# A change to a kernel

A Trainium2 kernel in raw Bass. Each change is traced through the code before it is run; then its result is given, and at the end why.

## The inputs

From the reference program:

~~~python
kernel_name = 'mk_gnn_resnorm_d2_gnn_r8_e5a633'
~~~

The reference program's inputs, by name, type and shape:

~~~text
x: float32 [6250, 256]
src: int32 [100000]
dst: int32 [100000]
L0_gnn_weight: float32 [512, 256]
L0_gnn_bias: float32 [256]
L1_gnn_W_gc: float32 [256, 256]
L1_gnn_b_gc: float32 [256]
L1_gnn_W_res: float32 [256, 256]
L1_gnn_b_res: float32 [256]
L1_gnn_Wg: float32 [256, 64]
L1_gnn_bg: float32 [64]
L1_gnn_w1: float32 [64, 256, 512]
L1_gnn_b1: float32 [64, 512]
L1_gnn_w2: float32 [64, 512, 256]
L1_gnn_b2: float32 [64, 256]
L1_gnn_gamma: float32 [256]
L1_gnn_beta: float32 [256]
~~~

## The kernel

This version passes the check below. Parts that the changes do not touch are left out, as marked.

~~~python
from contextlib import ExitStack
import concourse.bass as bass
from concourse import mybir
F32 = mybir.dt.float32
BF16 = mybir.dt.bfloat16
I32 = mybir.dt.int32
I16 = mybir.dt.int16
U8 = mybir.dt.uint8
F16 = mybir.dt.float16
U32 = mybir.dt.uint32
ALU = mybir.AluOpType
ACT = mybir.ActivationFunctionType
AX = mybir.AxisListType.X
P = 128
QUAD = 4
# ... lines 16 to 18 left out
WINS = GROUP // QUAD
SPAN = 16
PANELS = P // SPAN
# ... lines 22 to 40 left out
def wait_count(eng, sem, count):
    if not isinstance(count, int) or count > 0:
        eng.wait_ge(sem, count)
def dense_plan():
    first, tile = [], 0
    for m, n in PANEL_TILES:
        first.append(tile)
        tile += m * n
    groups, used = [], [0, 0, 0]
    for counts in GROUP_PANELS:
        units, slot = [], 0
        for kind, n in enumerate(counts):
            m = PANEL_TILES[kind][0]
            for _ in range(0, n, max(1, QUAD // m)):
                for u in range(max(1, m // QUAD)):
                    t = first[kind] + m * used[kind] + QUAD * u
# ... lines 57 to 77 left out
def gnn_kernel(nc, x, src, dst, w0, bias0, w_gc, b_gc, w_res, b_res, w_gate, b_gate,
               w1, b1, w2, b2, gamma, beta, out):
    N, D = x.shape
    EDGES = src.shape[0]
    NE, _, H = w1.shape
    DC = D // P
# ... lines 84 to 95 left out
    CODES = SPAN * NT
# ... lines 97 to 105 left out
    first_unit, first_panel, first_code = [], [], []
    u = p = 0
    for units in units_at:
        first_unit.append(u)
        first_panel.append(p)
        u += len(units)
        p += sum(last for unit in units for _, _, _, _, last in unit[2])
    NU, NPAN = u, p
    panels_by = [PANELS * (w + 1) for w in range(ND)]
    assert NU * QUAD == TD and NPAN == PANELS * ND
# ... lines 116 to 120 left out
    for L in range(2):
# ... lines 122 to 124 left out
        for st in range(ST + 1):
# ... lines 126 to 144 left out
    SLOTS = NE * CAP
    MAXBLK = NE + ASSIGN // P
    BL = -(-(MAXBLK + 8) // 8) * 8
    h_d = nc.dram_tensor("h_scratch", (NT * P, D), F32).ap()
    x2_d = nc.dram_tensor("x2_scratch", (NT * P, D), F32).ap()
    y_d = nc.dram_tensor("y_scratch", (YROWS, D), F32).ap()
    y01_d = nc.dram_tensor("y01_scratch", (NT * P, D), F32).ap()
    slot_d = nc.dram_tensor("slot_scratch", (SLOTS + P, 1), I32).ap()
    with ExitStack() as ctx:
        def sb(name, shape, dt):
            return ctx.enter_context(nc.sbuf_tensor(name, shape, dt))
        def sem(name):
            return ctx.enter_context(nc.semaphore(name))
        acc = sb("acc", [P, DC, ACCW], F32)
        X = sb("X", [P, NT, D], F32)
        Y = sb("Y", [P, NT, D], F32)
        idx_t = sb("idx_t", [P, ET], I32)
        rel_t = sb("rel_t", [P, ET - TD], BF16)
        code_t = sb("code_t", [P, TD], F32)
        codes3 = sb("codes", [P, 3, CODES], BF16)
        iota_code = sb("iota_code", [P, CODES], F16)
        far_t = sb("far_t", [P, ET], I16)
        lohi_t = sb("lohi_t", [P, 4, ET], U8)
        win_row = sb("win_row", [1, NWIN - QROW0 + NPAN], I32)
        gath = sb("gath", [P, 2, GROUP, D], F32)
        onehot = sb("onehot", [P, 2, GROUP, WIN], F32)
        oh_lo = sb("oh_lo", [P, 2, 2, 4, P], BF16)
        oh_hi = sb("oh_hi", [P, 2, 2, 4, NT], BF16)
        xs = sb("xs", [P, D], F32)
        xT = sb("xT", [P, DC, P], F32)
        w0_s = sb("w0_s", [P, 2 * DC, D], F32)
        wg_s = sb("wg_s", [P, DC, NE], F32)
        ident = sb("ident", [P, P], F32)
        iota_w = sb("iota_w", [P, WIN], F32)
        iota_lo = sb("iota_lo", [P, P], BF16)
        iota_hi = sb("iota_hi", [P, NT], BF16)
        bias_s = sb("bias_s", [P, D], F32)
        bias2_s = sb("bias2_s", [P, D], F32)
        ys = bias2_s
        zero_s = sb("zero_s", [P, D], F32)
        bg_s = sb("bg_s", [P, NE], F32)
        rdeg = sb("rdeg", [P, 6, NT], F32)
        DEG_IN, DEG_OUT, R_IN, RS_IN, RS_OUT, TMP = range(6)
        flag_s = sb("flag_s", [1, 1], I32)
        small = sb("small", [P, 8], F32)
        ones_f = sb("ones_f", [P, P], F32)
        ids_t = sb("ids_t", [P, NT, 2], I32)
        vals_t = sb("vals_t", [P, NT, 2], F32)
        blk_n = sb("blk_n", [1, 1], I32)
        banks = [ctx.enter_context(nc.psum_tensor(f"bank{i}", [P, 512], F32)) for i in range(8)]
# ... lines 195 to 202 stand in the diff
            w0_s[:, DC:2 * DC, :].rearrange("p c n -> p (c n)")[:, 0:CODES // 2].bitcast(BF16)]
        RC = len(codes)
        cols = CH * ROW
        srcI, dstI = (yflat[:, k * cols:(k + 1) * cols].bitcast(I32) for k in range(2))
        srcF, dstF = (yflat[:, k * cols:(k + 1) * cols] for k in range(2, 4))
        srcT, dstT, relT, maskT, hiT, tmpT, srcN, dstN = (
            yflat[:, 4 * cols + k * ET:4 * cols + (k + 1) * ET] for k in range(8))
        rows = yflat[0:1, 4 * cols + 8 * ET:]
        half_min, row_min = rows[:, 0:2 * NWIN], rows[:, 2 * NWIN:3 * NWIN]
        pair_min = rows[:, 3 * NWIN:3 * NWIN + PANEL_TILES[0][1]]
        base_row = rows[:, 3 * NWIN + QUAD * 4:3 * NWIN + QUAD * 4 + ET]
        assert 4 * cols + 8 * ET + 3 * NWIN + QUAD * 4 + ET <= NT * D
        wmin = small[:, 0:2 * CH]
        gflat = gath[:, :, :, :].rearrange("p a k d -> p (a k d)")
        aflat = acc[:, :, :].rearrange("p c n -> p (c n)")
        at = [0]
        def carve(flat, n, pattern=None, dt=F32, **dims):
            a = flat[:, at[0]:at[0] + n]
            at[0] += n
            if dt is not F32:
                a = a.bitcast(dt)
            return a.rearrange(pattern, **dims) if pattern else a
        sums_s = carve(gflat, 2 * D, "p (b c n) -> p b c n", b=2, c=DC)
        blk_e, blk_s, blk_new = (gflat[0:1, 2 * D + k * BL:2 * D + (k + 1) * BL].bitcast(I32) for k in range(3))
        assert 3 * BL <= 2 * D + 2 * D
        x2_s = carve(gflat, 2 * D, "p (b d) -> p b d", b=2)
        junk = carve(gflat, 2 * D, "p (b d) -> p b d", b=2)
        stats = carve(gflat, 6 * NT, "p (t s) -> p t s", s=6)
        row_t = carve(gflat, 8 * NT, "p (k t) -> p k t", k=8)
        SS, RN, SUM, DIFF, VAR, RSTD, NMR, T0 = range(8)
        assert at[0] <= 2 * GROUP * D
        chunk_stats = carve(gflat, DC * TURNS * 6, "p (c u s) -> p c u s", c=DC, s=6)
        col_stat = carve(gflat, 2 * DC, "p (c s) -> p c s", c=DC)
        gamma_c, beta_c, root_c, scale_c, shift_c = (carve(gflat, DC) for _ in range(5))
        row_eps = carve(gflat, 1)
        row_stat = carve(gflat, 2 * NT, "p (t s) -> p t s", s=2)
        PAIR = 2 * 2 * D
        assert at[0] <= 2 * GROUP * D - PAIR
        slot_flat = [onehot[:, h, :, :].rearrange("p k w -> p (k w)") for h in range(2)] + [
            w0_s[:, :, :].rearrange("p c n -> p (c n)"), gflat[:, 2 * GROUP * D - PAIR:2 * GROUP * D]]
        y01_s = [f.rearrange("p (w t d) -> p w t d", w=2, t=2) for f in slot_flat]
        x2T = junk.rearrange("p b (c n) -> p b c n", c=DC)
        at[0] = 4 * D + 2 * D
        G = SEVEN
        logit = carve(gflat, G * NE, "p (t e) -> p t e", t=G)
        top8 = carve(gflat, 8 * G, "p (t e) -> p t e", t=G)
        top8i = carve(gflat, 8 * G, "p (t e) -> p t e", t=G, dt=U32)
        top2f = carve(gflat, 2 * G)
        both = carve(gflat, G * NE // 2, "p (t e) -> p t e", t=G, dt=BF16)
        before = carve(gflat, NE // 2, dt=BF16)
# ... lines 253 to 258 left out
        pick = oh_lo[:, :, :, :, :].rearrange("p a s t n -> p (a s t n)").bitcast(F32)[:, 0:2 * G * NE] \
# ... lines 260 to 316 left out
        evac_done = sem("evac_done")
# ... lines 318 to 326 left out
        acc_step = sem("acc_step")
# ... lines 328 to 366 left out
        rank_mm = sem("rank_mm")
        slots_ready = sem("slots_ready")
        route_step = sem("route_step")
        slots_stored = [sem(f"slots_stored{b}") for b in range(2)]
        route_const = sem("route_const")
        blk_mm = sem("blk_mm")
        blk_step = sem("blk_step")
        blocks_ready = sem("blocks_ready")
        bid_full = [sem(f"bid_full{b}") for b in range(2)]
        w1_full = [sem(f"w1_full{b}") for b in range(2)]
        w2_full = [sem(f"w2_full{b}") for b in range(2)]
        gid_step = sem("gid_step")
        xg_full = [sem(f"xg_full{b}") for b in range(2)]
        xg_turned = sem("xg_turned")
        xgT_ready = sem("xgT_ready")
        b1_turned = sem("b1_turned")
        b1T_ready = sem("b1T_ready")
        mm1_done = sem("mm1_done")
        gelu_done = sem("gelu_done")
        mm2_done = sem("mm2_done")
        yo_ready = sem("yo_ready")
        yo_stored = [sem(f"yo_stored{b}") for b in range(2)]
        y_full = [sem(f"y_full{k}") for k in range(PAIR_SLOTS)]
        ya_added = sem("ya_added")
        yb_added = sem("yb_added")
        last_in = sem("last_in")
        y_turned = sem("y_turned")
        yT_kept = sem("yT_kept")
        col_step = sem("col_step")
        col_root = sem("col_root")
        affine_done = sem("affine_done")
        rows_summed = sem("rows_summed")
        rows_known = sem("rows_known")
        rows_rooted = sem("rows_rooted")
        norm_known = sem("norm_known")
        out_ready = sem("out_ready")
        out_stored = sem("out_stored")
        def spaced_wait(eng, s, count):
            if isinstance(count, int):
                wait_count(eng, s, count)
            else:
                eng.wait_ge(s, count)
                eng.sem_inc(spacer, 1)
        def parts(tiles):
            if isinstance(tiles[-1], int) and tiles[-1] == NT - 1:
                return [(0, 2, P, 0), (2, 2, P, 1), (4, 2, P, 2), (6, 1, LAST, 3)]
            return [(0, 2, P, 0), (2, 2, P, 1), (4, 3, P, 2)]
        turn_units = [(i, min(4, NT - i)) for i in range(0, NT, 4)]
# ... lines 415 to 420 stand in the diff
            return d[ds(first, n * rows), :].rearrange("(t p) d -> p t d", p=rows)
        def bcast(vec, n=P):
            return vec.rearrange("(a n) -> a n", a=1).to_broadcast([n, vec.shape[0]])
        def load_w2(eng, e, b, cond=None):
            eng.dma_start(w2_s[:, b, :, :], w2[ds(e, 1), :, :].rearrange(
                "a (c p) d -> p (a c) d", p=P), cond=cond).then_inc(w2_full[b], 16)
            eng.dma_start(b2_s[:, b, :], b2[ds(e, 1), :].to_broadcast([P, D]), cond=cond
                         ).then_inc(w2_full[b], 16)
        def weights_of(eng, blk):
            e = eng.value_load(blk_e[0:1, ds(blk, 1)], min_val=0, max_val=NE - 1)
            return e, eng.value_load(blk_new[0:1, ds(blk, 1)], min_val=0, max_val=1) > 0
        block = ctx.enter_context(nc.Block())
        @block.sync
        def _(sp):
            n_full = FULL - (CH - 1) * P
            for vec, t, loaded in ((src, srcI, src_in), (dst, dstI, dst_in)):
                tv = t.rearrange("p (c e) -> p c e", c=CH)
                sp.dma_start(tv[:, 0:CH - 1, :], vec[0:(CH - 1) * P * ROW].rearrange(
                    "(c p e) -> p c e", p=P, e=ROW)).then_inc(loaded, 16)
            sp.wait_ge(pads_set, 2)
            for vec, t, loaded in ((src, srcI, src_in), (dst, dstI, dst_in)):
                tv = t.rearrange("p (c e) -> p c e", c=CH)
                sp.dma_start(tv[0:n_full, CH - 1, :], vec[(CH - 1) * P * ROW:FULL * ROW]
                             .rearrange("(p e) -> p e", e=ROW)).then_inc(loaded, 16)
                sp.dma_start(tv[n_full:n_full + 1, CH - 1, 0:REST],
                             vec[FULL * ROW:EDGES].rearrange("(p e) -> p e", p=1)
                             ).then_inc(loaded, 16)
            sp.wait_ge(fill_set, 2)
            sp.dma_start(slot_d.rearrange("(p s) a -> p (s a)", p=P), fill).then_inc(slots_cleared, 16)
            def load_x(k, n):
                sp.dma_start(X[:, SEVEN * k:SEVEN * k + n, :], tile_rows(x, P * SEVEN * k, n, P)).then_inc(x_in[k], 16)
            w0v = w0.rearrange("(c p) n -> p c n", p=P)
            load_x(0, SEVEN)
            sp.dma_start(w0_s[:, 0:DC, :], w0v[:, 0:DC, :]).then_inc(weights_in, 16)
            sp.dma_start(bias_s[:, :], bcast(bias0)).then_inc(weights_in, 16)
            sp.dma_start(wg_s[:, :, :], w_gate.rearrange("(c p) n -> p c n", p=P)).then_inc(weights_in, 16)
            sp.dma_start(bg_s[:, :], bcast(b_gate)).then_inc(weights_in, 16)
            for k in range(1, SEVEN - 1):
                load_x(k, SEVEN)
            load_x(SEVEN - 1, SEVEN - 1)
            sp.dma_start(X[0:LAST, NT - 1, :], x[P * (NT - 1):N, :]).then_inc(x_in[SEVEN - 1], 16)
            def store_ys(L):
                for i in range(NT):
                    sp.wait_ge(prep_done, NT * L + i + 1)
                    sp.dma_start(y01_d[P * i:P * (i + 1), :], ys[:, :]).then_inc(ys_stored, 16)
            def load_back(L):
                sp.wait_ge(ys_stored, 16 * NT * (L + 1))
                sp.wait_ge(dense_done, ND * (L + 1))
# ... lines 469 to 480 left out
            def store_h(_, tiles):
                for first, n, _, k in parts(tiles):
                    sp.wait_ge(h_ready, tiles[first] + n)
                    sp.dma_start(tile_rows(h_d, P * tiles[first], n, P), Y[:, ds(tiles[first], n), :]
# ... lines 485 to 500 left out
            def load_ids(blk, b):
                first = sp.value_load(blk_s[0:1, ds(blk, 1)], min_val=0, max_val=SLOTS)
                sp.dma_start(bids_all[:, ds(blk, 1)], slot_d[ds(first, P), :]).then_inc(bid_full[b], 16)
            def load_w1(e, b, cond=None):
                sp.dma_start(w1_s[:, b, :, :], w1[ds(e, 1), :, :].rearrange(
                    "a (c p) h -> p (a c) h", p=P), cond=cond).then_inc(w1_full[b], 16)
                sp.dma_start(b1r_s[0:HC, b, :], b1[ds(e, 1), :].rearrange(
# ... lines 508 to 641 left out
            pool.wait_ge(x2_stored, 16 * NT)
            pairs = pool.value_load(blk_n[0:1, 0:1], min_val=2, max_val=(BL - 8) // 2)
            pool.wait_ge(y_cleared, 16 * NT)
            def gather_rows(blk, b):
                spaced_wait(pool, gid_step, 3 * (blk + 1))
                pool.indirect_dma_start(
                    out=xg_s[:, b, :], out_offset=None, in_=x2_d,
                    in_offset=bass.IndirectOffsetOnAxis(ap=gid_s[:, b:b + 1], axis=0)).then_inc(xg_full[b], 16)
            for b in range(2):
                gather_rows(b, b)
            pool.wait_ge(xg_turned, 1)
            gather_rows(2, 0)
            def blocks(j):
                for b in range(2):
                    blk = 2 * j + b
                    spaced_wait(pool, xg_turned, blk + 2)
                    gather_rows(blk + 3, 1 - b)
                    spaced_wait(pool, yo_ready, blk + 1)
                    pool.indirect_dma_start(
                        out=y_d, in_=yo_s[:, b, :], in_offset=None,
                        out_offset=bass.IndirectOffsetOnAxis(ap=bids_s[:, b:b + 1], axis=0),
                        bounds_check=ASSIGN - 1, oob_is_err=False).then_inc(yo_stored[b], 16)
            with pool.Fori(0, pairs) as j:
                blocks(j)
        @block.scalar
        def _(act):
            for n, t in enumerate((srcT, srcT, dstT, dstT)):
                c = n % CH
                m = P if c < CH - 1 else LASTROWS
                act.wait_ge(tabs_turned, n + 1)
                act.activation(t[:, c * ROW:c * ROW + QUAD * m].rearrange("p (q h) -> p q h", h=QUAD),
                               banks[4 + n][:, :].rearrange("p (h q) -> p q h", h=QUAD)[:, 0:m, :],
                               ACT.Copy).then_inc(tabs_done, 1)
            def copy_xs(L, i):
                wait_count(act, x_turned, NT * L + i)
                act.activation(xs[:, :], X[:, i, :], ACT.Copy).then_inc(xs_ready, 1)
            def turned_x(L, i):
                act.wait_ge(x_turned, NT * L + i + 1)
                act.activation(xT[:, :, :], TB[:, 0:D].rearrange("p (c n) -> p c n", c=DC),
                               ACT.Copy).then_inc(xT_ready, 1)
            def keep_panels(st):
                n = first_panel[st]
                code = QUAD * first_unit[st]
                for w, _, unit_parts in units_at[st]:
                    for slot, _, tiles, _, last in unit_parts:
                        code += tiles
                        if last:
                            act.wait_ge(code_done, code)
# ... lines 690 to 697 stand in the diff
            act.wait_ge(fill_set, 2)
            for st in range(ST):
                if st < NT:
                    act.dma_start(y_d[2 * P * st:2 * P * (st + 1), :].rearrange("(p r) d -> p r d", p=P),
                                  zero_s[:, :].unsqueeze(1).to_broadcast([P, 2, D])).then_inc(y_cleared, 16)
                keep_panels(st)
                if st < NT:
                    turned_x(0, st)
                    if st + 1 < NT:
                        if (st + 1) % SEVEN == 0:
                            act.wait_ge(x_in[(st + 1) // SEVEN], 32 if st + 1 == NT - SEVEN else 16)
                        copy_xs(0, st + 1)
                    act.wait_ge(prep_mm, st + 1)
                    wait_count(act, ys_stored, 16 * st)
                    act.activation(ys[:, :], MB[:, 0:D], ACT.Copy).then_inc(prep_done, 1)
            act.wait_ge(deg_ready, 1)
            act.activation(rdeg[:, RS_IN, :], rdeg[:, R_IN, :], ACT.Sqrt)
            act.activation(rdeg[:, RS_OUT, :], rdeg[:, TMP, :], ACT.Sqrt).then_inc(sqrt_done, 1)
            act.wait_ge(sums_final, 1)
            def stage_first(i):
                spaced_wait(act, sums_mm, i - 1)
                act.activation(sums_s[:, 0, :, :], acc[:, :, ds(P * i, P)], ACT.Copy
                               ).then_inc(sums_staged[0], 1)
            def square(_, tiles):
                if len(tiles) == 2:
                    stage_first(tiles[0] + 2)
                for b, i in enumerate(tiles):
                    spaced_wait(act, squares, i - 1)
                    spaced_wait(act, sums_used, i + 1)
                    act.activation(junk[:, b, :], Y[:, ds(i, 1), :].rearrange("p a d -> p (a d)"), ACT.Square,
                                   accum_out=row_t[:, SS, ds(i, 1)]).then_inc(squares, 1)
            def squares_of(s, groups):
                n = G * len(groups)
                for q in range(0, n, 2):
                    square(q, [2 * G * s + t for t in (q, q + 1) if t < n])
                spaced_wait(act, squares, 2 * G * s + n)
                act.activation(row_t[:, RN, ds(2 * G * s, n)], row_t[:, SS, ds(2 * G * s, n)], ACT.Sqrt
                               ).then_inc(norms_done, 1)
            stage_first(0)
            in_pairs(act, NG7, squares_of)
            act.wait_ge(rsqrt_asked, 1)
            act.activation(row_t[:, RSTD, :], row_t[:, VAR, :], ACT.Sqrt).then_inc(sqrt_done, 1)
            def scale_h(group, tiles):
                for b, i in enumerate(tiles):
                    spaced_wait(act, x1_ready, i + 1)
                    act.activation(Y[:, ds(i, 1), :].rearrange("p a d -> p (a d)"), X[:, ds(i, 1), :].rearrange("p a d -> p (a d)"), ACT.Copy,
                                   scale=rdeg[:, RS_OUT, ds(i, 1)]).then_inc(h_ready, 1)
            in_sevens(act, NT, scale_h)
# ... lines 746 to 750 left out
            def stage_sums(tiles):
                for b, i in enumerate(tiles):
                    spaced_wait(act, sums_mm, NT + i - 1)
                    act.activation(sums_s[:, b, :, :], acc[:, :, ds(P * i, P)], ACT.Copy
                                   ).then_inc(sums_staged[b], 1)
            def keep_x2(tiles):
                for b, i in enumerate(tiles):
                    act.wait_ge(x2_turned, i + 1)
                    act.activation(x2T[:, b, :, :], banks[2 + b][:, 0:D].rearrange("p (c n) -> p c n", c=DC),
                                   ACT.Copy).then_inc(x2T_ready, 1)
                for b, i in enumerate(tiles):
                    spaced_wait(act, x2_ready, i + 1)
                    act.activation(Y[:, ds(i, 1), :].rearrange("p a d -> p (a d)"), x2_s[:, b, :], ACT.Copy
# ... lines 764 to 797 left out
            for u, (i, n) in enumerate(turn_units):
                act.wait_ge(y_turned, u + 1)
                for c in range(DC):
                    last = act.activation(yT[:, c, P * i:P * i + tokens(i, n)],
                                          banks[2 * (u % 4) + c][:, 0:tokens(i, n)], ACT.Copy)
# ... lines 803 to 836 left out
        def _(pe):
# ... lines 838 to 853 left out
            pe.matmul(banks[3][:, 0:ET - 512], ones_f[0:1, :], base_row[:, 512:ET], start=True, stop=True
                      ).then_inc(base_spread, 1)
            pe.wait_ge(tabs_made, 4)
            pe.matmul(banks[1][0:1, 0:1], small[:, 5:6], ones_f[:, 0:1], start=True, stop=True
                      ).then_inc(flag_summed, 1)
            pe.wait_ge(win_set, 1)
            pe.wait_ge(tabs_done, 2 * CH)
            pe.wait_ge(weights_in, 4 * 16)
            def sums(L, st):
                g = ST * L + st
                half = st % 2
                pe.wait_ge(onehot_ready, g + 1)
                if st >= 2:
                    pe.wait_ge(acc_step, acc_sparse[L][st - 2])
                for k in range(GROUP):
                    q, t = k // QUAD, k % QUAD
                    pe.wait_ge(gath_full[half * GROUP + k], 16 * (g // 2 + 1))
                    for c in range(DC):
                        last = pe.matmul(WINB[half][:, (q * DC + c) * WIN:(q * DC + c + 1) * WIN],
                                         gath[:, half, k, c * P:(c + 1) * P], onehot[:, half, k, :],
                                         start=(t == 0 and c == 0), stop=(t == QUAD - 1), skip_group_check=True)
                    if k % 2 == 1:
                        last.then_inc(pairs_done, 1)
            def degrees(e):
                b = e % 2
                for t in range(QUAD):
                    for s in range(2):
                        last = pe.matmul(HISTB[s], oh_lo[:, b, s, t, :], oh_hi[:, b, s, t, :],
                                         start=(e + s + t == 0), stop=(e == HU - 1 and t == QUAD - 1),
                                         skip_group_check=True)
                last.then_inc(hist_done, 1)
            def dense(L, st, a, b):
                w, lo, hi = slices_at[st]
                for j in range(max(a, lo), min(b, hi)):
                    c, h = j // NT, j % NT
                    if j == 0:
                        pe.wait_ge(evac_done, 2 * (NPAN * L + panels_by[w]))
                        if w > 1:
                            pe.wait_ge(acc_step, acc_dense[L][w - 2])
                        if L == 0 and w == 0:
                            for k in range(SEVEN):
                                pe.wait_ge(x_in[k], 16 if k < SEVEN - 1 else 32)
                    last = pe.matmul(DB[w % 2][:, c * P:(c + 1) * P], X[:, h, c * P:(c + 1) * P], panel[:, w % 2, h, :],
                                     start=(h == 0), stop=(h == NT - 1))
                    if j == SLICES - 1:
                        last.then_inc(dense_done, 1)
            def build(L, n, p, e, part):
                _, offset, tiles, first, last_part = part
# ... lines 902 to 917 stand in the diff
                wait_count(pe, prep_done, NT * L + i)
                for c in range(DC):
                    last = pe.transpose(TB[:, c * P:(c + 1) * P], xs[:, c * P:(c + 1) * P], ident[:, :])
                last.then_inc(x_turned, 1)
            def prep(L, i):
                pe.wait_ge(xT_ready, NT * L + i + 1)
                for c in range(DC):
                    last = pe.matmul(MB[:, 0:D], xT[:, c, :], w0_s[:, c, :], start=(c == 0), stop=(c == DC - 1))
                last.then_inc(prep_mm, 1)
            def step(L, st):
                e = hist_first[st] if L == 0 else HU + first_unit[st]
                if L == 0:
                    pe.wait_ge(hist_ready, e + 1)
                    degrees(e)
                    e += 1
                n = TD * L + QUAD * first_unit[st]
                p = NPAN * L + first_panel[st]
                lo, hi = slices_at[st][1:]
                chunks = 1 + sum(len(unit[2]) for unit in units_at[st])
                k = 1
                dense(L, st, lo, lo + (hi - lo) // chunks)
                for _, _, unit_parts in units_at[st]:
                    pe.wait_ge(hist_ready, e + 1)
                    for part in unit_parts:
                        build(L, n, p, e, part)
                        p += part[4]
                        dense(L, st, lo + (hi - lo) * k // chunks, lo + (hi - lo) * (k + 1) // chunks)
                        k += 1
                    if L == 0:
                        degrees(e)
                    n += QUAD
                    e += 1
                if st < NT:
                    turn_x(L, st)
                if L == 0:
                    pe.wait_ge(hist_ready, e + 1)
                    degrees(e)
                sums(L, st)
                if st < NT:
                    prep(L, st)
            for st in range(ST):
                step(0, st)
            def far_sums(L):
                pe.wait_ge(acc_step, acc_final[L])
                beyond = pe.value_load(flag_s[0:1, 0:1], min_val=0, max_val=ET * P)
                with pe.If(beyond > 0):
                    with pe.Fori(0, ET) as t:
                        spaced_wait(pe, far_gath[L], 16 * (t + 1))
# ... lines 966 to 1118 left out
        def _(dve):
# ... lines 1120 to 1172 left out
            v.tensor_scalar(maskT[:, 0:TD], relT[:, 0:TD], float(SPAN), None, ALU.is_ge)
            link(v.tensor_scalar(maskT[:, TD:ET], relT[:, TD:ET], float(WIN), None, ALU.is_ge))
            link(v.tensor_copy(tmpT[:, 0:TD], hiT[:, 0:TD].bitcast(I32)))
            link(v.scalar_tensor_tensor(code_t[:, :], tmpT[:, 0:TD], float(SPAN), relT[:, 0:TD], ALU.mult, ALU.add))
# ... lines 1177 to 1202 left out
            def degree_one_hots(e, t):
                wait_count(dve, hist_done, e - 1)
                for s in range(2):
                    for o, io, w, part in ((oh_lo, iota_lo, P, 0), (oh_hi, iota_hi, NT, 1)):
                        last = v.tensor_tensor(
                            o[:, e % 2, s, :, :], io[:, :].unsqueeze(1).to_broadcast([P, QUAD, w]),
                            lohi_t[:, 2 * s + part, t:t + QUAD].unsqueeze(2).to_broadcast([P, QUAD, w]),
                            ALU.is_equal)
                last.then_inc(hist_ready, 1)
            def src_one_hots(u, t):
                e = HU + u
                if u < 2:
                    dve.wait_ge(hist_done, HU)
                else:
                    dve.wait_ge(code_done, TD + QUAD * (u - 1))
                v.tensor_tensor(oh_lo[:, e % 2, 0, :, :], iota_lo[:, :].unsqueeze(1).to_broadcast([P, QUAD, P]),
                                lohi_t[:, 0, t:t + QUAD].unsqueeze(2).to_broadcast([P, QUAD, P]), ALU.is_equal
                                ).then_inc(hist_ready, 1)
            def code_one_hots(L, u, t):
                for k in range(QUAD):
                    n = TD * L + QUAD * u + k
                    wait_count(dve, code_done, n + 1 - RC)
                    v.tensor_scalar(codes[n % RC], iota_code[:, :], code_t[:, t + k:t + k + 1], None, ALU.is_equal
                                    ).then_inc(code_ready, 1)
            added = [0]
            def add_windows(L, st):
                dve.wait_ge(pairs_done, GROUP // 2 * (ST * L + st + 1))
                first = [dve.value_load(win_row[0:1, WINS * st + q:WINS * st + q + 1], min_val=0, max_val=N - 1)
                         for q in range(WINS)]
                for q in range(WINS):
                    dve.wait_ge(acc_step, added[0])
                    a = acc[:, :, bass.ds(first[q], WIN)]
                    v.tensor_tensor(a, a, WINB[st % 2][:, q * DC * WIN:(q + 1) * DC * WIN].rearrange(
                        "p (c w) -> p c w", c=DC), ALU.add).then_inc(acc_step, 1)
                    added[0] += 1
            def panel_row(t):
                at_row = NWIN - QROW0
                for m, n in PANEL_TILES:
                    if t < m * n:
                        return at_row + t // m
                    t -= m * n
                    at_row += n
            def first_tile(w, slot):
                return [t + part[1] for t, unit_parts in groups[w] for part in unit_parts
                        if part[0] == slot and part[3]][0]
            def add_panels(L, st):
                rows = [panel_row(first_tile(w, slot)) for w, slot in panel_adds(st)]
                first = [dve.value_load(win_row[0:1, r:r + 1], min_val=0, max_val=N - 1) for r in rows]
                for (w, slot), at_dst in zip(panel_adds(st), first):
                    dve.wait_ge(dense_done, ND * L + w + 1)
                    dve.wait_ge(acc_step, added[0])
                    a = acc[:, :, bass.ds(at_dst, SPAN)]
# ... lines 1255 to 1267 stand in the diff
                e = hist_first[st]
                u = first_unit[st]
                degree_one_hots(e, TD + GROUP * st)
                for _, t, _ in units_at[st][0:1]:
                    code_one_hots(0, u, t)
                one_hots(0, st)
                for _, t, _ in units_at[st][0:1]:
                    degree_one_hots(e + 1, t)
                if st > 0:
                    add_windows(0, st - 1)
                add_panels(0, st)
                for _, t, _ in units_at[st][1:]:
                    code_one_hots(0, u + 1, t)
                    degree_one_hots(e + 2, t)
                degree_one_hots(e + 1 + len(units_at[st]), TD + GROUP * st + QUAD)
            added[0] += 1
            for st in range(ST):
                step0(st)
            add_windows(0, ST - 1)
            def far_windows(L):
                dve.wait_ge(acc_step, acc_final[L])
                beyond = dve.value_load(flag_s[0:1, 0:1], min_val=0, max_val=ET * P)
                with dve.If(beyond > 0):
                    dve.wait_ge(far_const, L + 1)
                    with dve.Fori(0, ET) as t:
                        v.tensor_copy(far_idx, idx_t[:, bass.ds(t, 1)])
                        v.tensor_copy(far_dst, far_t[:, bass.ds(t, 1)]).then_inc(far_step[L], 1)
                        spaced_wait(dve, far_step[L], (NFAR + 1) * t + 1)
                        dve.sem_inc(far_taken[L], 1)
                        with dve.Fori(0, NFAR) as w:
                            v.tensor_scalar(far_onehot, iota_far, far_dst, None, ALU.is_equal
                                            ).then_inc(far_ready[L], 1)
                            dve.wait_ge(far_mm[L], NFAR * t + w + 1)
                            v.tensor_scalar(far_dst, far_dst, float(-FARW), None, ALU.add)
                            for c in range(DC):
                                a = acc[:, c, bass.ds(FARW * w, FARW)]
                                last = v.tensor_tensor(a, a, WINB[c][:, 0:FARW], ALU.add)
                            last.then_inc(far_step[L], 1)
                            spaced_wait(dve, far_step[L], (NFAR + 1) * t + w + 2)
                dve.sem_inc(sums_final, 1)
            far_windows(0)
            dve.wait_ge(hist_done, HU)
            v.tensor_scalar(rdeg[:, DEG_IN, :], HISTB[1], 1.0, None, ALU.max)
            link(v.tensor_scalar(rdeg[:, DEG_OUT, :], HISTB[0], 1.0, None, ALU.max))
            v.reciprocal(rdeg[:, R_IN, :], rdeg[:, DEG_IN, :])
            link(v.reciprocal(rdeg[:, TMP, :], rdeg[:, DEG_OUT, :]))
            dve.sem_inc(deg_ready, 1)
            dve.wait_ge(y_back, 16 * SEVEN)
# ... lines 1316 to 1330 left out
                               X[:, ds(i, 1), :].rearrange("p a d -> p (a d)")).then_inc(stats_done, 1)
            def norms(s, n):
                spaced_wait(dve, norms_done, s + 1)
                rn = row_t[:, RN, ds(2 * G * s, n)]
                v.reciprocal(rn, rn).then_inc(norms_ready, 1)
                spaced_wait(dve, norms_ready, s + 1)
            def combine_and_finish(s, groups):
                n = G * len(groups)
                for q in range(0, n, 2):
                    combine(q, [2 * G * s + t for t in (q, q + 1) if t < n])
                    if not (isinstance(s, int) and s == 0):
                        if q == 0:
                            norms(s - 1, 2 * G)
                        residual([2 * G * (s - 1) + q, 2 * G * (s - 1) + q + 1])
            in_pairs(dve, NG7, combine_and_finish)
            left = NG7 // 2
            for i in range(2 * G * (left - 1) + G + 1, 2 * G * left, 2):
                residual([i, i + 1])
            norms(left, G)
            residual(list(range(2 * G * left, NT)))
            dve.wait_ge(stats_done, NT)
            def row_norm(roots):
                me, ve, mo, vo = (stats[:, :, k] for k in (1, 2, 4, 5))
                v.tensor_tensor(row_t[:, SUM, :], me, mo, ALU.add)
                v.tensor_tensor(row_t[:, VAR, :], ve, vo, ALU.add)
                link(v.tensor_tensor(row_t[:, DIFF, :], me, mo, ALU.subtract))
                link(v.tensor_tensor(row_t[:, DIFF, :], row_t[:, DIFF, :], row_t[:, DIFF, :], ALU.mult))
                link(v.scalar_tensor_tensor(row_t[:, VAR, :], row_t[:, DIFF, :], D / 4.0, row_t[:, VAR, :],
                                            ALU.mult, ALU.add))
                link(v.tensor_scalar(row_t[:, VAR, :], row_t[:, VAR, :], 1.0 / D, LN_EPS, ALU.mult, ALU.add))
                dve.sem_inc(rsqrt_asked, 1)
                dve.wait_ge(sqrt_done, roots)
                link(v.reciprocal(row_t[:, RSTD, :], row_t[:, RSTD, :]))
                link(v.scalar_tensor_tensor(row_t[:, NMR, :], row_t[:, SUM, :], -0.5, row_t[:, RSTD, :],
                                            ALU.mult, ALU.mult))
            row_norm(2)
            def norm_x(_, tiles):
                for b, i in enumerate(tiles):
                    xi = X[:, ds(i, 1), :].rearrange("p a d -> p (a d)")
                    v.tensor_scalar(xi, xi, row_t[:, RSTD, ds(i, 1)], row_t[:, NMR, ds(i, 1)], ALU.mult, ALU.add
                                    ).then_inc(x1_ready, 1)
            in_sevens(dve, NT, norm_x)
            dve.wait_ge(bias1_in, 32)
            link(v.tensor_tensor(bias_s[:, :], bias_s[:, :], bias2_s[:, :], ALU.add))
            def add_bias(i):
                dve.wait_ge(prep_mm, NT + i + 1)
                dve.wait_ge(ys_stored, 16 * (NT + i))
                v.tensor_tensor(ys[:, :], MB[:, 0:D], bias_s[:, :], ALU.add).then_inc(prep_done, 1)
# ... lines 1379 to 1384 stand in the diff
                    if k == 0:
                        one_hots(1, st)
                        if st > 0:
                            add_windows(1, st - 1)
                            if st <= NT:
                                add_bias(st - 1)
                        else:
                            for j in range(4):
                                dve.wait_ge(h_stored[j], 16 * (NG7 if j < 3 else 1))
                        add_panels(1, st)
# ... lines 1395 to 1401 stand in the diff
                    add_panels(1, st)
            dve.wait_ge(sums_mm, NT)
            added[0] += 1
            for st in range(ST):
                step1(st)
            add_windows(1, ST - 1)
            far_windows(1)
            dve.wait_ge(route_const, 9)
            dve.wait_ge(y_back, 32 * SEVEN)
            STEPS = 13
            def make_x2(tiles):
                for b, i in enumerate(tiles):
                    dve.wait_ge(sums_mm, NT + i + 1)
                    wait_count(dve, x2_turned, i - 1)
                    wait_count(dve, x2_kept, i - 1)
                    v.scalar_tensor_tensor(x2_s[:, b, :], banks[b][:, 0:D], rdeg[:, RS_IN, ds(i, 1)],
                                           Y[:, ds(i, 1), :].rearrange("p a d -> p (a d)"), ALU.mult, ALU.add
                                           ).then_inc(x2_ready, 1)
            def step(g, n, ins, spaced=False):
                ins.then_inc(route_step, 1)
                (spaced_wait if spaced else wait_count)(dve, route_step, STEPS * g + n)
            def choose(g, half):
                dve.wait_ge(logit_mm, G * (g + 1))
                step(g, 1, v.tensor_tensor(
                    logit, banks[4 + half][:, 0:G * NE].rearrange("p (t e) -> p t e", t=G),
                    bg_s[:, :].unsqueeze(1).to_broadcast([P, G, NE]), ALU.add), spaced=True)
                for t in range(G):
                    last = v.max(top8[:, t, :], logit[:, t, :])
                step(g, 2, last, spaced=True)
                for t in range(G):
                    last = v.max_index(top8i[:, t, :], top8[:, t, :], logit[:, t, :])
                step(g, 3, last)
            def mark(g):
                step(g, 4, v.tensor_copy(top2f.rearrange("p (t k) -> p t k", k=2), top8i[:, :, 0:2]))
                step(g, 5, v.tensor_tensor(pick.rearrange("p t k e -> p (t k) e"),
                                           iota_e.unsqueeze(1).to_broadcast([P, 2 * G, NE]),
                                           top2f.unsqueeze(2).to_broadcast([P, 2 * G, NE]), ALU.is_equal))
                v.tensor_copy(vals_t[:, ds(G * g, G), :], top8[:, :, 0:2])
                if isinstance(g, int) and g == NG7 - 1:
                    v.tensor_tensor(both[:, 0:G - 1, :], pick[:, 0:G - 1, 0, :], pick[:, 0:G - 1, 1, :], ALU.add)
                    step(g, 6, v.memset(both[:, G - 1, :], 0.0))
                    step(g, 7, v.tensor_tensor(both[0:LAST, G - 1, :], pick[0:LAST, G - 1, 0, :],
                                               pick[0:LAST, G - 1, 1, :], ALU.add))
                else:
                    dve.sem_inc(route_step, 1)
                    step(g, 7, v.tensor_tensor(both, pick[:, :, 0, :], pick[:, :, 1, :], ALU.add))
                dve.sem_inc(both_ready, 1)
            def place(s, g, half):
# ... lines 1450 to 1644 left out
~~~

## The check

Each version is built for the chip and then run in the instruction-level simulator with its race detector on. The run must end, and the outputs must be finite and agree with the reference within bounds. A version can fail by a data race, a semaphore race, a deadlock, NaN or inf, wrong values, a read of memory that it has not written, or a refusal by the build. The simulator fills memory that was never written with NaN and refuses most reads of bytes that still belong to an earlier tile.

## Change 1, to the kernel above

~~~diff
--- before.py
+++ after.py
@@ -195,8 +195,8 @@
         WINB = banks[0:2]
         HISTB = [banks[2][:, NT * k:NT * (k + 1)] for k in range(2)]
         TB, MB = banks[3][:, 0:D], banks[3][:, D:2 * D]
-        DB = banks[4:6]
-        BB = banks[6:8]
+        DB = [banks[4][:, DC * P * k:DC * P * (k + 1)] for k in range(2)]
+        BB = [[banks[k] for k in ks] for ks in ((6, 7, 5), (6, 7, 5, 2))]
         yflat = Y[:, :, :].rearrange("p t d -> p (t d)")
         panel = yflat.rearrange("p (b h n) -> p b h n", b=2, h=NT)
         codes = [codes3[:, k, :] for k in range(3)] + [
@@ -415,6 +415,8 @@
         pair_units = [(i, min(2, NT - i)) for i in range(0, NT, 2)]
         bank_units = [(i, min(BANK_ROWS, NT - i)) for i in range(0, NT, BANK_ROWS)]
         norm_groups = [bank_units[u:u + NORM_BANKS] for u in range(0, len(bank_units), NORM_BANKS)]
+        def half_bank(L, p, k):
+            return BB[L][(2 * p + k) % len(BB[L])]
         def tokens(i, n):
             return min(N - P * i, P * n)
         def tile_rows(d, first, n, rows):
@@ -690,8 +692,8 @@
                             wait_count(act, dense_done, w - 1)
                             for k, (h0, h1) in enumerate(HALVES):
                                 act.activation(panel[:, w % 2, h0:h1, SPAN * slot:SPAN * (slot + 1)],
-                                               BB[k][:, 0:SPAN * (h1 - h0)].rearrange("p (h n) -> p h n", n=SPAN),
-                                               ACT.Copy).then_inc(evac_done, 1)
+                                               half_bank(0, n, k)[:, 0:SPAN * (h1 - h0)]
+                                               .rearrange("p (h n) -> p h n", n=SPAN), ACT.Copy).then_inc(evac_done, 1)
                             n += 1
             act.wait_ge(x_in[0], 16)
             copy_xs(0, 0)
@@ -902,16 +904,17 @@
                 for k in range(tiles):
                     t = offset + k
                     pe.wait_ge(code_ready, n + t + 1)
-                    if k == 0 and first and p > 0:
-                        pe.wait_ge(evac_done, 2 * p - 1)
+                    halves_free = [max(2 * p + h + 1 - len(BB[L]), 2 * NPAN * L) for h in range(2)]
+                    if k == 0 and first:
+                        wait_count(pe, evac_done, halves_free[0])
                     start, stop = first and k == 0, last_part and k == tiles - 1
                     code = codes[(n + t) % RC]
                     (a0, a1), (b0, b1) = HALVES
-                    pe.matmul(BB[0][:, 0:SPAN * (a1 - a0)], oh_lo[:, e % 2, 0, t, :], code[:, SPAN * a0:SPAN * a1],
+                    pe.matmul(half_bank(L, p, 0)[:, 0:SPAN * (a1 - a0)], oh_lo[:, e % 2, 0, t, :], code[:, SPAN * a0:SPAN * a1],
                               start=start, stop=stop)
-                    if k == 0 and first and p > 0:
-                        pe.wait_ge(evac_done, 2 * p)
-                    pe.matmul(BB[1][:, 0:SPAN * (b1 - b0)], oh_lo[:, e % 2, 0, t, :], code[:, SPAN * b0:SPAN * b1],
+                    if k == 0 and first:
+                        wait_count(pe, evac_done, halves_free[1])
+                    pe.matmul(half_bank(L, p, 1)[:, 0:SPAN * (b1 - b0)], oh_lo[:, e % 2, 0, t, :], code[:, SPAN * b0:SPAN * b1],
                               start=start, stop=stop).then_inc(code_done, 1)
             def turn_x(L, i):
                 pe.wait_ge(xs_ready, NT * L + i + 1)
@@ -1255,13 +1258,13 @@
                     v.tensor_tensor(a, a, DB[w % 2][:, 0:DC * P].rearrange("p (c n) -> p c n", c=DC)
                                     [:, :, SPAN * slot:SPAN * (slot + 1)], ALU.add).then_inc(acc_step, 1)
                     added[0] += 1
-            def keep_panel(L, w, part, code):
+            def keep_panel(L, w, part, code, p):
                 dve.wait_ge(code_done, code)
                 wait_count(dve, dense_done, ND * L + w - 1)
                 slot = part[0]
                 for k, (h0, h1) in enumerate(HALVES):
                     v.tensor_tensor(panel[:, w % 2, h0:h1, SPAN * slot:SPAN * (slot + 1)],
-                                    BB[k][:, 0:SPAN * (h1 - h0)].rearrange("p (h n) -> p h n", n=SPAN),
+                                    half_bank(L, p, k)[:, 0:SPAN * (h1 - h0)].rearrange("p (h n) -> p h n", n=SPAN),
                                     rdeg[:, RS_OUT, h0:h1].unsqueeze(2).to_broadcast([P, h1 - h0, SPAN]),
                                     ALU.mult).then_inc(evac_done, 1)
             def step0(st):
@@ -1379,6 +1382,7 @@
             def step1(st):
                 u = first_unit[st]
                 code = TD + QUAD * u
+                p = NPAN + first_panel[st]
                 for k, (w, t, unit_parts) in enumerate(units_at[st]):
                     src_one_hots(u + k, t)
                     code_one_hots(1, u + k, t)
@@ -1395,7 +1399,8 @@
                     for part in unit_parts:
                         code += part[2]
                         if part[4]:
-                            keep_panel(1, w, part, code)
+                            keep_panel(1, w, part, code, p)
+                            p += 1
                 if not units_at[st]:
                     one_hots(1, st)
                     add_windows(1, st - 1)
~~~

### Trace

1. The hunks, in order.
- Hunk 1: `DB` moves from banks 4 and 5 to two column ranges of bank 4, `DC*P` columns each. `BB` becomes a ring: banks (6, 7, 5) for layer 0, banks (6, 7, 5, 2) for layer 1.
- Hunk 2: new `half_bank(L, p, k)` returns `BB[L][(2*p + k) % len(BB[L])]`.
- Hunk 3: ScalarE `keep_panels` reads `half_bank(0, n, k)`; the increments of `evac_done` are unchanged.
- Hunk 4: TensorE `build` writes `half_bank(L, p, h)`; the two waits on `evac_done` become `halves_free[h]`.
- Hunk 5: VectorE `keep_panel` gains `p` and reads `half_bank(L, p, k)`. `add_panels` reads `DB[w % 2]`, now in bank 4.
- Hunks 6 and 7: `step1` starts `p` at `NPAN + first_panel[st]` and adds 1 per finished panel.

2. Shapes. `TB, MB = banks[3][:, 0:D], banks[3][:, D:2*D]` needs D ≤ 256. `y01_s` rearranges slots of `PAIR = 4*D` words and also `w0_s`, which holds `2*DC*D` words per partition, so DC = 2 and D = 256. Then `DB[0]` is columns 0:256 and `DB[1]` is columns 256:512 of a 512-column bank. `DB[w % 2][:, c*P:(c+1)*P]` and `[:, 0:DC*P]` stay inside. `SEVEN` loads of seven tiles give NT = 49, and `PANELS = 128 // 16 = 8`.

3. Do writer and reader name the same bank? TensorE uses `p = NPAN * L + first_panel[st]` and `p += part[4]`. ScalarE uses `n = first_panel[st]` and `n += 1` under `if last`. VectorE uses `NPAN + first_panel[st]` and `p += 1` under `if part[4]`. All three count alike. Every operand is an fp32 PSUM bank read by ScalarE or VectorE, which is legal.

4. Ring waits, layer 0 (length 3). Half m = 2p + h sits in ring slot m % 3, and its evacuation brings `evac_done` to m + 1. The previous user is half m − 3, done at count m − 2, and `halves_free = 2p + h + 1 − 3 = m − 2`.
- p = 0: banks 6, 7; counts clamp to 0 and `wait_count` emits nothing.
- p = 1: banks 5, 6; waits 0 and 1. Count 1 is half 0, bank 6.
- p = 2: banks 7, 5; waits 2 and 3, halves 1 and 2, banks 7 and 5.
- p = NPAN − 1: waits 2·NPAN − 4 and 2·NPAN − 3, below the layer total 2·NPAN.
The Trainium skill (PSUM — Partial Sum Buffer) states that ScalarE and VectorE queues are strict FIFO and that engine-attached increments fire on completion, so count m + 1 belongs to half m. The waits only drop below the old `2p − 1` and `2p`, so no new wait cycle forms.

5. Ring waits, layer 1 (length 4). `halves_free = max(m − 3, 2·NPAN)`. The previous user m − 4 is done at m − 3. For the first four halves, m = 2·NPAN … 2·NPAN + 3, the clamp gives 2·NPAN, which is every layer-0 evacuation by ScalarE. NPAN = 8·ND makes 2·NPAN a multiple of 4, so layer 1 opens on banks 6, 7, then 5, 2. VectorE increments follow TensorE's layer-1 builds, which follow the wait for 2·NPAN, so the two incrementing engines do not mix.

6. First use of bank 5 and bank 2. Bank 5 is read by ScalarE as `banks[4 + n]`, n = 1, and TensorE passes `pe.wait_ge(tabs_done, 2 * CH)` before `step(0, 0)`; that orders it. Bank 2 holds `HISTB`, read by VectorE at `v.tensor_scalar(rdeg[:, DEG_IN, :], HISTB[1], ...)` and its linked neighbour. The first write into bank 2 is panel NPAN + 1, after `pe.wait_ge(code_ready, n + t + 1)` on a layer-1 code, which VectorE produces later in its queue than those reads. `degrees` runs only under `L == 0`. Some other uses of banks 2 and 5 between or after the layers lie in lines left out.

7. Written-bits in bank 4. Do two groups stand open together? `dense` runs j upward with `c, h = j // NT, j % NT`: c = 0 takes j = 0…48 with `start` at h = 0 and `stop` at h = 48, then c = 1 takes j = 49…97. Group w finishes at `j == SLICES - 1` before group w + 1 begins, provided `slices_at` (left out) walks w in order. A `start` clears bits over the bank but keeps data, and every earlier group is complete by then. Values in the other half survive.

8. Access order on bank 4. TensorE, at `j == 0` of group w, waits on `evac_done` ≥ `2 * (NPAN * L + panels_by[w])` and, for `w > 1`, on `acc_step` ≥ `acc_dense[L][w - 2]`. VectorE reads `DB[w % 2]` in `add_panels` after `dve.wait_ge(dense_done, ND * L + w + 1)`. Is the read of group w − 1 ordered against the writes of group w?
- w = 0: TensorE writes columns 0:256, then `dense_done` = 1.
- VectorE may then read columns 0:256, up to eight adds, one per slot.
- w = 1: TensorE writes columns 256:512 after `evac_done` ≥ 32 only; `w > 1` is false, so no `acc_step` wait exists.
- Middle w: the wait covers the adds of w − 2, the same half, and not those of w − 1, the other half.
- Last w = ND − 1: the same; ND ≥ 2 is needed for any of this, and the `w % 2` and `w - 2` terms are written for that case.

9. Does an indirect chain close it? `evac_done` ≥ 16(w + 1) needs the builds of group w's panels, hence VectorE codes. Those order the start of group w after VectorE work issued before those codes. The adds of w − 1 need all 98 matmuls of w − 1 first; `step` spreads `dense` chunks and `build` calls through every step, so group w's chunks follow w − 1's directly while `add_panels(0, st)` sits between code productions. For closure, all adds of w − 1 would have to be covered by a VectorE increment that TensorE awaits, directly or through another engine, before j = 0 of w. No printed wait does so, and `pe.wait_ge(acc_step, acc_sparse[L][st - 2])` trails by two steps. `slices_at` and `panel_adds` are left out, so the exact step of overlap cannot be fixed. In the old code the pair touched banks 4 and 5. Now both touch bank 4 on all 128 partitions. The Trainium skill (PSUM — Partial Sum Buffer) states that two engines on one bank and quadrant collide even at disjoint columns, and that guarding goes by bank, not address.

10. Weighing. The rings of steps 3 to 6 close on `halves_free` and `code_ready`; step 7 leaves values intact. The open fault is step 8: TensorE writes to one half of bank 4 with no printed order against VectorE reads of the other half, first met at w = 1 of layer 0. The missing order is structural rather than dependent on timing. The doubt is whether the omitted plan orders the pair. The forecast is a PSUM bank conflict reported as a data race.

Verdict before the run: it fails with a data race (chance of passing: 30 in 100).

### Result

The version failed with a data race.

~~~text
PsumBankConflict: PSUM bank conflict (core 0): DVE READ(bank4) and the earlier PE WRITE(bank4) both use PSUM bank 4, partitions 0-31, and nothing orders them: the earlier instruction is PE instruction #717 and engine DVE is only synchronized with PE instructions through #687.
Prior Instruction I-7998 :  PE Matmult out=[dt.float32@bank4_set+256:[[512, 128], [1, 128]]] in=[dt.float32@Y_set+7680:[[12544, 128], [1, 128]], dt.float32@X_set+2816:[[12544, 128], [1, 128]]] start_tensor_calc=False stop_tensor_calc=False tile_size=(128, 128) tile_position=(0, 0) 
Current Instruction I-18872 : DVE TensorTensor out=[dt.float32@acc_set:R[DVE_tmp_18875][[12768, 128], [6384, 2], [1, 16]]] in=[dt.float32@acc_set:R[DVE_tmp_18875][[12768, 128], [6384, 2], [1, 16]], dt.float32@bank4_set:[[512, 128], [128, 2], [1, 16]]] op=AluOpType.add  update:S[acc_step]++1
~~~

## Why change 1 failed

Another version passed the same check. Against the failing version:

~~~diff
--- before.py
+++ after.py
@@ -195,8 +195,8 @@
         WINB = banks[0:2]
         HISTB = [banks[2][:, NT * k:NT * (k + 1)] for k in range(2)]
         TB, MB = banks[3][:, 0:D], banks[3][:, D:2 * D]
-        DB = [banks[4][:, DC * P * k:DC * P * (k + 1)] for k in range(2)]
-        BB = [[banks[k] for k in ks] for ks in ((6, 7, 5), (6, 7, 5, 2))]
+        DB = banks[4:6]
+        BB = [[banks[k] for k in ks] for ks in ((6, 7), (6, 7, 2))]
         yflat = Y[:, :, :].rearrange("p t d -> p (t d)")
         panel = yflat.rearrange("p (b h n) -> p b h n", b=2, h=NT)
         codes = [codes3[:, k, :] for k in range(3)] + [
~~~

The cause is `DB = [banks[4][:, DC * P * k:DC * P * (k + 1)] for k in range(2)]`, which puts both dense accumulators in bank 4.

The matmul I-7998 writes `bank4_set+256`, which is `DB[1]` with c = 0. Its inputs give h = 11: 2816 = 11·256, and 7680 = 49·128 + 11·128. I-18872 is the add in `add_panels` reading `DB[0]`, slot 0. The pair is an odd and an even group, likely w = 1 and w = 0 of layer 0.

VectorE waits on `dense_done` only for its own group. TensorE waits on `acc_dense[L][w - 2]`, the same half, and only under `if w > 1`. So TensorE continues into the other half (#717) while VectorE is synchronized only through #687.

The rule comes from the Trainium skill (PSUM — Partial Sum Buffer): two engines on one bank and quadrant collide even at disjoint columns. The message applies the same rule. Where the two overlap on a chip, that page gives `PSUM_COLLISION`, status 1004, and wrong reads (not run).

The same waits stand in the passing kernel, protected by `DB = banks[4:6]`: adjacent groups use different banks. The repair restores that line and removes bank 5 from both `BB` rings, which cures the conflict.

The trace in hindsight. Step 8 decided it, finding no `acc_step` wait for group w − 1, and step 9 applied the bank rule.

Steps 7 and 9 rested on the left-out `slices_at`, `panel_adds` and `SLICES`; step 6 rested on the left-out `link` and on unseen uses of banks 2 and 5. The message confirms step 2's D = 256 and NT = 49 (row 12544 = 49·256). It settles step 10's doubt: the omitted plan does not order the pair. The passing version keeps `halves_free` and bank 2 in layer 1, which clears them in the simulator for its shorter rings. The rings with bank 5 are not run to the end. The trace named no second fault.

To carry over. When two alternating PSUM buffers are packed into column halves of one bank, check that TensorE's writes to one half are ordered against the other engine's reads of the other half. A wait on the group two back guards only the same half.
